# A change to a kernel

A Trainium2 kernel in raw Bass for eight cores. Each change is traced through the code before it is run; then its result is given, and at the end why.

## The inputs

From the reference program:

~~~python
kernel_name = 'mk_seq_postln_d1_jaxref_4096_dffe32'
def setup_inputs(seed: int = 0):
    np.random.seed(seed)
    _w = jnp.asarray
    def _L0_attn_setup():
        import jax, jax.numpy as jnp
        import numpy as np
        EMB_DIM = 4096
        N_HEADS = 32
        QKV_DIM = EMB_DIM // N_HEADS
        B, S = (4, 4096)
        key = jax.random.key(seed)
        ks = jax.random.split(key, 7)
        std = 1.0 / np.sqrt(EMB_DIM)
        x = jax.random.normal(ks[0], (B, S, EMB_DIM), dtype=jnp.float32)
        Wq = jax.random.normal(ks[1], (EMB_DIM, QKV_DIM, N_HEADS), dtype=jnp.float32) * std
        bq = jnp.zeros((QKV_DIM, N_HEADS), dtype=jnp.float32)
        Wk = jax.random.normal(ks[2], (EMB_DIM, QKV_DIM, 1), dtype=jnp.float32) * std
        bk = jnp.zeros((QKV_DIM, 1), dtype=jnp.float32)
        Wv = jax.random.normal(ks[3], (EMB_DIM, QKV_DIM, 1), dtype=jnp.float32) * std
        bv = jnp.zeros((QKV_DIM, 1), dtype=jnp.float32)
        return {'x': x, 'Wq': Wq, 'bq': bq, 'Wk': Wk, 'bk': bk, 'Wv': Wv, 'bv': bv}
    _L0_attn_in = _L0_attn_setup()
    def _L0_ffn_setup():
        import jax, jax.numpy as jnp
        import numpy as np
        SCALING = 32.0 / 16.0
        key = jax.random.key(seed)
        ks = jax.random.split(key, 7)
        B, T, D, O, R, E = (4, 2048, 4096, 4096, 16, 8)
        x = jax.random.normal(ks[0], (B, T, D), dtype=jnp.float32)
        base_W = jax.random.normal(ks[1], (O, D), dtype=jnp.float32) * D ** (-0.5)
        base_b = jax.random.normal(ks[2], (O,), dtype=jnp.float32) * 0.01
        router_W = jax.random.normal(ks[3], (2 * E - 1, D), dtype=jnp.float32) * D ** (-0.5)
        router_b = jax.random.normal(ks[4], (2 * E - 1,), dtype=jnp.float32) * 0.01
        A = jax.random.normal(ks[5], (E, R, D), dtype=jnp.float32) * D ** (-0.5)
        Bm = jax.random.normal(ks[6], (E, O, R), dtype=jnp.float32) * R ** (-0.5)
        assigned_idx = 0
        others = [i for i in range(E) if i != assigned_idx]
        expert_map = jnp.array([assigned_idx] * E + others, dtype=jnp.int32)
        return {'x': x, 'base_W': base_W, 'base_b': base_b, 'router_W': router_W, 'router_b': router_b, 'A': A, 'B': Bm, 'expert_map': expert_map}
    _L0_ffn_in = _L0_ffn_setup()
    _d = {
        "L0_attn_x": _L0_attn_in["x"],
        "L0_attn_Wq": _L0_attn_in["Wq"],
        "L0_attn_bq": _L0_attn_in["bq"],
        "L0_attn_Wk": _L0_attn_in["Wk"],
        "L0_attn_bk": _L0_attn_in["bk"],
        "L0_attn_Wv": _L0_attn_in["Wv"],
        "L0_attn_bv": _L0_attn_in["bv"],
        "L0_ffn_base_W": _L0_ffn_in["base_W"],
        "L0_ffn_base_b": _L0_ffn_in["base_b"],
        "L0_ffn_router_W": _L0_ffn_in["router_W"],
        "L0_ffn_router_b": _L0_ffn_in["router_b"],
        "L0_ffn_A": _L0_ffn_in["A"],
        "L0_ffn_B": _L0_ffn_in["B"],
        "L0_ffn_expert_map": _L0_ffn_in["expert_map"],
    }
    _x0 = _d["L0_attn_x"]
    _d["L0_attn_x"] = jax.random.normal(jax.random.fold_in(jax.random.key(seed), 1), (2, 8192, 4096), dtype=_x0.dtype)
    del _x0
    return _d
~~~

## The kernel

This version passes the check below. Parts that the changes do not touch are left out, as marked.

~~~python
from contextlib import ExitStack
import numpy as np
import ml_dtypes
import concourse.bass as bass
import concourse.mybir as mybir
from concourse.bass_utils import run_bass_kernel_spmd
F32 = mybir.dt.float32
BF16 = mybir.dt.bfloat16
I32 = mybir.dt.int32
AF = mybir.ActivationFunctionType
ALU = mybir.AluOpType
AX = mybir.AxisListType
NT = 2048
T = 16
NCH = 32
D = 4096
NHS = 16
HW = 256
SCALE_Q = 1.0 / float(np.sqrt(128.0))
EPS = 1e-5
NQP = 64
AHEAD = 7
SUMMED = 11
NSTEP = 8 * T
ZCOLS = 13 * HW
NJ = 6
def bf(a):
    return np.ascontiguousarray(a).astype(ml_dtypes.bfloat16)
class Sem:
    def __init__(self, nc, st, name):
        self.h = st.enter_context(nc.semaphore(name))
        self.n = 0
    def inc(self, instr, amount=1):
        instr.then_inc(self.h, amount)
        self.n += amount
        return self.n
class Ring:
    def __init__(self, nc, st, name, r):
        self.s = [Sem(nc, st, f"{name}{i}") for i in range(r)]
        self.r = r
        self.i = 0
    def issue(self, eng, out, in_):
        self.s[self.i % self.r].inc(eng.dma_start(out, in_), 16)
        self.i += 1
    def landed(self, eng, i):
        eng.wait_ge(self.s[i % self.r].h, 16 * (i // self.r + 1))
def ahead_order():
    order = [(0, 0), (0, 1), (1, 0), (1, 1)]
    for t in range(2, 12):
        order += [(0, t), (1, t)]
    assert len(order) == 24
    order += [(0, t) for t in range(12, 16)]
    order += [(1, t) for t in range(12, 16)]
    for h in range(2, AHEAD):
        order += [(h, t) for t in range(T)]
    return order
def gemm_mms(n):
    return 18 + n % 2
def beside_order():
    per = sum(gemm_mms(n) for n in range(NSTEP)) / NSTEP
    total = sum(gemm_mms(n) for n in range(NSTEP)) // NCH
    left = {h: list(range(T)) for h in range(AHEAD, 12)}
    order = []
    h = AHEAD
    for j in range(total):
        s0, s1 = j * NCH / per, (j + 1) * NCH / per
        raw = [t for t in left[h] if s1 <= 8 * (t + 1) + 1 and h < SUMMED]
        has = [t for t in left[h] if s0 >= 8 * (t + 1) + 6]
        t = max(raw) if raw else min(has)
        left[h].remove(t)
        order.append((h, t, not raw))
        if not left[h]:
            h += 1
    assert h == 11, h
    return order, left[11]
BESIDE, REST = beside_order()
JOBS = [("z", h, t, False) for h, t in ahead_order()]
NA = len(JOBS)
JOBS += [("z", h, t, o) for h, t, o in BESIDE]
NB = len(JOBS)
AFTER = [("z", 11, t, True) for t in REST[:4]]
AFTER += [("ar", None, 0, True), ("z", 11, REST[4], True), ("ar", None, 1, True),
          ("z", 11, REST[5], True), ("ar", None, 2, True), ("ar", None, 3, True)]
assert len(REST) == 6
for _t in range(T):
    AFTER.append(("d", 12, _t, True))
    if _t + 4 < T:
        AFTER.append(("ar", None, _t + 4, True))
JOBS += AFTER
NJOB = len(JOBS)
RAW = {(h, t): not o for kind, h, t, o in JOBS if kind == "z"}
FIRST, FINAL = {}, {}
RAWEND = {}
STORE = {}
BY_ACT, BY_DVE, BY_AR = {}, {}, {}
# ... lines 96 to 108 left out
NSTORE = len(STORE)
SLOT = {h: h % 2 for h in range(14)}
SLOT[14], SLOT[15] = 2, 0
TURN = {}
for _h in range(NHS):
    TURN[_h] = sum(1 for g in range(_h) if SLOT[g] == SLOT[_h])
START = np.concatenate([[0], np.cumsum([gemm_mms(n) for n in range(NSTEP)])]).tolist()
def done_step(k):
    e = (k - NA + 1) * NCH
    return next(n for n in range(NSTEP) if START[n + 1] >= e)
W_BEFORE = {2: 2, 3: 8, 4: 20, 5: 33, 6: 46}
V_AFTER = {7: 0, 15: 1, 28: 2, 31: 3}
NZA = 8
W_TILE = {h: (done_step(FINAL[h - 2]) + 2) // 8 + 1 for h in (9, 10, 11, 12)}
assert max(W_TILE.values()) < T, W_TILE
SUM_AT = {9: W_TILE[9] + 1, 10: W_TILE[10] + 1}
def row_home(t):
    return t if t < 6 else t - 6
SLOTS_U = (4, 9, 14, 19, 24, 29)
SLOTS_V = (10, 21)
PER = [0, 0, 7, 7, 7] + [8] * 9 + [3, 0]
assert sum(PER) == NJ * T
ROWS_AFTER = {0: [3], 1: [4], 2: [5], 3: [6], 4: [7], 5: [8], 6: [9, 10], 7: [11], 8: [12],
              9: [13], 10: [14], 11: [15]}
def build_program():
    nc = bass.Bass("TRN2", target_bir_lowering=False, dynamic_dma_scratch_size=4096)
    def dram(name, shape, dt=F32, kind="ExternalInput"):
        return nc.dram_tensor(name, shape, dt, kind=kind).ap()
# ... lines 137 to 162 left out
    iota_h = nc.inline_tensor(bf(np.tile(io.reshape(1, 120), (128, 1))), "c_iota")
    st = ExitStack()
    with st:
        st.enter_context(nc.allow_low_precision(reason="sums in float32, rounded once as stored"))
        mk = lambda name: Sem(nc, st, name)
        base0 = ((nc.sbuf_base + 31) // 32) * 32
        top = nc.sbuf_usable_end
        mem = {}
        def place(at, *what):
            for name, n, dt in what:
                sz = n * (2 if dt is BF16 else 4)
                mem[name] = nc.alloc_sbuf_tensor_at(name, [128, n], dt, offset=at)
                at += (sz + 31) // 32 * 32
            assert at <= top, (what[-1][0], at, top)
            return at
        at = place(base0, ("xT", T * D, BF16))
        wat = at
        at = place(at, ("w0", NCH * HW, BF16), ("w1", NCH * HW, BF16))
        at = place(at, ("wr", SUMMED * HW, BF16), ("std", T, F32), ("ep2", T, F32),
                   ("bn2", T * 54, F32), ("mv2", 2 * T, F32), ("ln2", T, F32), ("rs2", T, F32), ("nmn", T, F32),
                   ("nm2", T, F32))
        regQ = at
        at = place(regQ, ("qk", T * 256, BF16))
        place(regQ, *[(f"wqs{i}", 2048, BF16) for i in range(4)])
        regT = at
        at = place(regT + 8192, ("wqk", NCH * 258, BF16), ("wv", NCH * 128, BF16),
                   ("biasqk", 256, F32))
        regV = at
        at = place(regV, ("vT", NT, BF16))
        place(at, *[(f"za{i}", HW, BF16) for i in range(NZA)])
        at = place(at, *[(f"zo{i}", HW, BF16) for i in range(4)])
        b1 = place(regT, ("qe0", 2048, BF16), ("qe1", 2048, BF16), ("p0", 2048, BF16),
                   ("p1", 2048, BF16), ("dmask", 2048, BF16), ("vm0", 512, BF16),
                   ("vm1", 512, BF16), ("e0", 128, F32), ("ou0", 128, F32))
        wvat = regT + 8192 + NCH * 258 * 2
        assert b1 <= wvat
        b1 = place(wvat, *[(f"km{i}{x}", 128, BF16) for i in range(2) for x in range(2)],
                   ("qm0", 128, BF16), ("qm1", 128, BF16), ("nm", 128, BF16),
                   ("nmsw", 128, BF16), ("tq0", 128, BF16), ("tq1", 128, BF16))
        after_attention = b1
        place(b1, ("t1q", 128, F32))
        b1 = place(b1, ("e1", 128, F32), ("ou1", 128, F32), ("rc", 64, F32))
        place(b1, ("dmask0", 2048, BF16))
        b1 = place(b1, ("sq", 2048, BF16))
        assert b1 <= wvat + NCH * 128 * 2
        b1 = place(b1, ("onef", 128, F32), ("oneb", 128, BF16), ("sxb", 128, F32))
        assert b1 <= regV, (b1, regV)
        place(at, ("sr0", 512, BF16), ("sr1", 512, BF16), ("idm", 128, BF16), ("idf", 128, F32),
              ("sel", 6, F32), ("sxn", T, F32), ("var1", T, F32), ("lnv", T, F32),
              ("rst", T, F32), ("epsc", 1, F32), ("bvc", 1, F32), ("bqc", 1, F32),
              ("bqs", 32, F32), ("kmx", 1, F32), ("kmn", 1, F32))
        c1 = place(regT, ("btb", D, BF16), ("bb8", D, BF16))
        regC = c1
        c1 = place(regC, ("arw", NCH * 143, BF16))
        c1 = place(c1, ("ars0", 143, F32), ("ars1", 143, F32), ("ars2", 143, F32))
        assert c1 <= after_attention, (c1, after_attention)
        c2 = place(regV, ("rbb", 15, F32), ("iota", 120, BF16), ("emi", 15, I32), ("emf", 15, F32),
                   ("oh", 120, F32),
                   ("lg0", 15, F32), ("lg1", 15, F32), ("nmx0", 1, F32), ("nmx1", 1, F32),
                   ("er0", 15, F32), ("er1", 15, F32), ("sme0", 1, F32), ("sme1", 1, F32),
                   ("rcp", 1, F32), ("m8", 8, F32), ("rest", 15, F32), ("ps", 15, F32),
                   ("w8x", 120, F32), ("w8", 8, F32), ("hb0", 128, BF16), ("hb1", 128, BF16))
        assert c2 <= regV + 2 * NT, (c2, regV)
        place(regC, ("w2", NCH * HW, BF16))
        f1 = regC + NCH * HW * 2
        place(f1, ("tm0", 512, F32), ("tm1", 512, F32), *[(f"yo{i}", 512, F32) for i in range(3)])
        w2at = regC
        w12n = (w2at - (wat + NCH * HW * 2)) // 2 + NCH * HW
# ... lines 231 to 236 left out
        pS = [st.enter_context(nc.psum_tensor(f"pS{i}", [128, 1024], F32)).ap() for i in range(2)]
        pN = st.enter_context(nc.psum_tensor("pN", [128, 512], F32)).ap()
        pM = st.enter_context(nc.psum_tensor("pM", [128, 512], F32)).ap()
        pF = [st.enter_context(nc.psum_tensor(f"pF{i}", [128, 512], F32)).ap() for i in range(2)]
        pC = [pS[0][:, 0:512], pS[0][:, 512:1024], pS[1][:, 0:512], pS[1][:, 512:1024]]
        pV = [pN, pM]
        xT = m["xT"].rearrange("p (t c n) -> p t c n", t=T, c=NCH)
        W = [m[f"w{i}"].rearrange("p (c n) -> p c n", c=NCH) for i in range(3)]
        wqk = m["wqk"].rearrange("p (c n) -> p c n", c=NCH)
        wv = m["wv"].rearrange("p (c n) -> p c n", c=NCH)
        arw = m["arw"].rearrange("p (c n) -> p c n", c=NCH)
        qk = m["qk"].rearrange("p (t n) -> p t n", t=T)
        bn2 = m["bn2"].rearrange("p (t n) -> p t n", t=T)
        vT, WRt, idm, idf = m["vT"], m["wr"], m["idm"], m["idf"]
        QE = [m["qe0"], m["qe1"]]
        PB = [m["p0"], m["p1"]]
        KM = [[m["km00"], m["km01"]], [m["km10"], m["km11"]]]
        QM = [m["qm0"], m["qm1"]]
        low_, high_ = m["sel"][:, 0:1], m["sel"][:, 1:2]
        m4_ = [m["sel"][:, 2 + j:3 + j] for j in range(4)]
        def oT(t):
            return qk[:, t, 0:128]
        def hwT(t):
            return qk[:, t, 128:256]
        def slab(h, lo, hi):
            if h in (13, 14):
                return bass.AP(w12h, (h - 13) * (w12n - NCH * HW) + lo * HW,
                               [[w12n, 128], [HW, hi - lo], [1, HW]])
            return W[SLOT[h]][:, lo:hi, :]
        def w12(c):
            return bass.AP(w12h, c * HW, [[w12n, 128], [w12n - NCH * HW, 2], [1, HW]])
        s_id = mk("s_id"); s_idm = mk("s_idm"); s_bq = mk("s_bq"); s_bqr = mk("s_bqr"); s_bqp = mk("s_bqp")
        s_bqk = mk("s_bqk"); s_bv = mk("s_bv"); s_kv = mk("s_kv"); s_wv = mk("s_wv"); s_one = mk("s_one")
# ... lines 270 to 282 left out
        s_km = mk("s_km"); s_vm = mk("s_vm"); s_qx = mk("s_qx"); s_s = mk("s_s")
        s_ex = mk("s_ex"); s_nd = mk("s_nd"); s_xt = mk("s_xt"); s_tr = mk("s_tr")
        s_dv = mk("s_dv"); s_mn = mk("s_mn"); s_sx = mk("s_sx"); s_ot = mk("s_ot"); s_fold = mk("s_fold")
        s_sq = mk("s_sq"); s_vr = mk("s_vr"); s_vs = mk("s_vs"); s_lnv = mk("s_lnv")
        s_std = mk("s_std"); s_v = mk("s_v")
        s_ar = mk("s_ar"); s_bt = mk("s_bt"); s_c3 = mk("s_c3"); s_b8 = mk("s_b8")
# ... lines 289 to 295 left out
        def w_landed(eng, h, j):
            eng.wait_ge(s_w[SLOT[h]][j].h, 16 * (TURN[h] + 1))
        def evicted(eng, k):
            if k in BY_ACT:
                eng.wait_ge(s_ge.h, BY_ACT[k] + 1)
            elif k in BY_DVE:
                eng.wait_ge(s_gd.h, BY_DVE[k] + 1)
            else:
                eng.wait_ge(s_ga.h, BY_AR[k] + 1)
        def corr_jobs(t):
            return range(sum(PER[:t]), sum(PER[:t + 1]))
        with nc.Block() as blk:
            @blk.gpsimd
            def _(g):
                def load_w(h):
                    s = SLOT[h]
                    if h >= 2 and h != 14:
                        before = [x for x in range(h) if SLOT[x] == s][-1]
                        g.wait_ge(s_g.h, FINAL[before] + 1)
                        if before < SUMMED:
                            g.wait_ge(s_wr.h, 4 * (before + 1))
                    for j in range(4):
                        s_w[s][j].inc(g.dma_start(slab(h, 8 * j, 8 * j + 8),
                                                  wt_d[h, :, 8 * j:8 * j + 8, :]), 16)
# ... lines 320 to 346 left out
                def km(a):
                    if a >= 2:
                        g.wait_ge(s_s.h, 8 * (a - 1))
                    k_ = qk[:, a, 128:256]
                    s_km.inc(g.tensor_scalar(out=KM[a % 2][0], in0=k_, scalar1=low_, scalar2=high_,
                                             op0=ALU.mult, op1=ALU.add))
                    s_km.inc(g.tensor_scalar(out=KM[a % 2][1], in0=k_, scalar1=high_, scalar2=low_,
                                             op0=ALU.mult, op1=ALU.add))
# ... lines 355 to 368 left out
                def vm(H):
                    a, hf = H // 2, H % 2
                    if H >= 2:
                        g.wait_ge(s_nd.h, 4 * (H - 1))
                    dst = bass.AP(mem[f"vm{H % 2}"], 0, [[512, 128], [132, 4], [32, 4], [1, 4]])
                    src = vT[:, a * 128:a * 128 + 128].rearrange(
                        "p (g f s j) -> p f s g j", g=4, f=2, s=4)[:, hf]
                    s_vm.inc(g.tensor_copy(dst, src))
                vm(0)
                vm(1)
                for a in range(T):
# ... lines 380 to 382 left out
                    if a + 1 < T:
                        km(a + 1)
                        vm(2 * a + 2)
                        vm(2 * a + 3)
                g.wait_ge(s_nd.h, NSTEP)
                for half in range(2):
                    cs = slice(16 * half, 16 * half + 16)
# ... lines 390 to 409 left out
                def store_z(k):
                    kind, h, t, o = JOBS[k]
                    evicted(sy, k)
                    ring, zo = (r_za, f"za{k % NZA}") if k < NA else (r_z, f"zo{(STORE[k] - NA) % 4}")
                    ring.issue(sy, z_d[t * 128:t * 128 + 128, h * HW:h * HW + HW], m[zo])
# ... lines 415 to 442 left out
                def load_row(t):
                    if t < 6:
                        sy.wait_ge(s_vv.h, t + 1)
                    elif t < 12:
                        sy.wait_ge(s_y.h, 8 * (t - 6) + 8)
                    else:
                        sy.wait_ge(s_vv.h, t - 5)
                    r = slice(t * 128, t * 128 + 128)
                    s_row[t % 6][0].inc(sy.dma_start(rows[t][:, 0:1536], z_d[r, 0:1536]), 16)
                    s_row[t % 6][1].inc(sy.dma_start(rows[t][:, 1536:ZCOLS], z_d[r, 1536:ZCOLS]), 16)
# ... lines 453 to 479 left out
            def _(te):
                def mm(k, c):
                    kind, h, t, o = JOBS[k]
                    out = pF[k % 2]
                    if c == 0:
                        if k < 32 and t > 0:
                            te.wait_ge(s_x[t].h, 16)
                        if k >= 2:
                            evicted(te, k - 2)
                        if o:
                            te.wait_ge(s_fold.h, t + 1)
                        if kind == "ar" and t == 0:
                            te.wait_ge(s_ar.h, 32)
                    if k == 0 and c % 8 == 0:
                        te.wait_ge(s_x0[c // 8].h, 16)
                    if h is not None and k == FIRST[h]:
                        if c % 8 == 0:
                            w_landed(te, h, c // 8)
                        if c == 2 * h:
                            te.wait_ge(s_eye.h, h + 1)
                    if kind == "ar":
                        ins = te.matmul(out[:, 0:143], xT[:, t, c, :], arw[:, c, :],
                                        start=(c == 0), stop=(c == NCH - 1))
                        if c == NCH - 1:
                            s_g.inc(ins)
                        return
                    ins = te.matmul(out[:, 0:HW], xT[:, t, c, :], W[SLOT[h]][:, c, :],
                                    start=(c == 0), stop=(kind == "z" and c == NCH - 1))
                    if c < NCH - 1:
                        return
                    if kind == "d":
                        if t == 0:
                            te.wait_ge(s_bt.h, 16)
                        te.wait_ge(s_hte.h, t + 1)
                        ins = te.matmul(out[:, 0:HW], hwT(t), m["btb"][:, h * HW:h * HW + HW],
                                        start=False, stop=True)
                    s_g.inc(ins)
                def values(gq):
                    bank = pN if gq % 2 == 0 else pM
                    if gq == 0:
                        te.wait_ge(s_wv.h, 32)
                    if gq >= 2:
                        te.wait_ge(s_ve.h, gq - 1)
                    for c in range(NCH):
                        ins = te.matmul(bank.rearrange("p (t n) -> p t n", t=4), wv[:, c, :],
                                        xT[:, 4 * gq:4 * gq + 4, c, :],
                                        start=(c == 0), stop=(c == NCH - 1))
                    s_vq.inc(ins)
                for k in range(NA):
                    for c in range(NCH):
# ... lines 530 to 532 left out
                    if k == NA - 12:
                        te.wait_ge(s_bqr.h, 1)
                        te.wait_ge(s_id.h, 32)
                        te.wait_ge(s_ve.h, 4)
                        s_bqp.inc(te.matmul(pN[:, 0:128], m["biasqk"][:, 0:128], idf,
                                            start=True, stop=True))
                te.wait_ge(s_kv.h, 32)
                te.wait_ge(s_wqr.h, NQP)
                te.wait_ge(s_one.h, 1)
                for t in range(T):
                    if t >= 2:
                        te.wait_ge(s_qe.h, t - 1)
                    for c in range(NCH):
                        ins = te.matmul(pS[t % 2][:, 0:257], xT[:, t, c, :], wqk[:, c, 0:257],
                                        start=(c == 0), stop=(c == NCH - 1))
                    s_q.inc(ins)
                def scores(n):
                    a, hf, s = n // 8, (n // 4) % 2, n % 4
                    if s == 0:
                        te.wait_ge(s_km.h, 2 * a + 2)
                        te.wait_ge(s_qx.h, 2 * a + hf + 1)
                    if n >= 1:
                        te.wait_ge(s_ex.h, 2 * n)
                    else:
                        te.wait_ge(s_qe.h, T)
                    for g in range(4):
                        r = slice(32 * g, 32 * g + 32)
                        ins = te.matmul(pC[g], KM[a % 2][hf][r, :],
                                        QE[hf][r, s * 512:s * 512 + 512], start=True, stop=True)
                    s_s.inc(ins)
                def reduce_p(n):
                    H, s = n // 4, n % 4
                    te.wait_ge(s_ex.h, 2 * n + 2)
                    if s == 0:
                        te.wait_ge(s_vm.h, H + 1)
                        if H == 0:
                            te.wait_ge(s_pz.h, 6)
                            te.wait_ge(s_ve.h, 4)
                        else:
                            te.wait_ge(s_xt.h, H)
                    for g in range(4):
                        b = (s * 4 + g) * 32
                        ins = te.matmul(pN[32 * g:32 * g + 32, :], m[f"vm{H % 2}"][:, b:b + 32],
                                        PB[n % 2][:, g * 512:g * 512 + 512],
                                        start=(s == 0), stop=(s == 3))
                    s_nd.inc(ins)
                def turn_e(H):
                    te.wait_ge(s_xt.h, H + 1)
                    if H == 0:
                        te.wait_ge(s_id.h, 32)
                        te.wait_ge(s_ve.h, 4)
                    elif H % 2 == 0:
                        te.wait_ge(s_ot.h, H // 2)
                    elif H >= 3:
                        te.wait_ge(s_vs.h, H // 2)
                    else:
                        te.wait_ge(s_dv.h, 1)
                    s_tr.inc(te.transpose(pM[:, 0:128], m[f"e{H % 2}"], idf))
                def mean_o(a):
                    te.wait_ge(s_dv.h, 2 * a + 2)
                    te.wait_ge(s_sx.h, a + 1)
                    te.matmul(pM[:, 0:128], m["onef"], m[f"ou{a % 2}"], start=True, stop=False)
                    s_mn.inc(te.matmul(pM[:, 0:128], m["sxb"], idf, start=False, stop=True))
                def var_x(a, after):
                    te.wait_ge(s_sq.h, a + 1)
                    te.wait_ge(s_dv.h, after)
                    te.matmul(pM, m["oneb"], m["sr0"], start=True, stop=False)
                    s_vr.inc(te.matmul(pM, m["oneb"], m["sr1"], start=False, stop=True))
                def turn_h(t):
                    te.wait_ge(s_hw.h, t + 1)
                    if t >= 1:
                        te.wait_ge(s_hte.h, t)
                    else:
                        te.wait_ge(s_vs.h, T)
                    s_ht.inc(te.matmul(pM[:, 0:128], m[f"hb{t % 2}"], idm, start=True, stop=True))
                k, c = NA, 0
                for n in range(NSTEP):
                    a, i = n // 8, n % 8
                    scores(n)
                    if n >= 1 and n % 4 != 1:
                        reduce_p(n - 1)
                    for x in range(gemm_mms(n)):
                        if n % 4 == 1 and x == 8:
                            reduce_p(n - 1)
                        mm(k, c)
                        c += 1
                        if c == NCH:
                            k, c = k + 1, 0
                        if x == 9:
                            if i == 1 and a >= 1:
                                turn_e(2 * a - 1)
                            if i == 2 and a >= 1:
                                mean_o(a - 1)
                            if i == 5:
                                turn_e(2 * a)
                            if i == 0 and a >= 2:
                                var_x(a - 2, 2 * a - 1)
                assert k == NB and c == 0
                reduce_p(NSTEP - 1)
                for k in range(NB, NJOB):
                    kind, h, t, o = JOBS[k]
                    for c in range(NCH):
                        mm(k, c)
                        if k == NB and c == 8:
                            var_x(T - 2, 2 * T - 1)
                        if k == NB and c == 28:
                            turn_e(2 * T - 1)
                        if k == NB + 1 and c == 16:
                            mean_o(T - 1)
                        if k == NB + 5 and c == 24:
                            te.wait_ge(s_ot.h, T)
                            var_x(T - 1, 2 * T)
                        if k == FIRST[12] - 1 and c == 16:
                            turn_h(0)
                        if kind == "d" and t + 1 < T and c == 16:
                            turn_h(t + 1)
                def unit_u(t):
# ... lines 650 to 655 left out
                    for c in range(NCH):
                        if t == 0:
# ... lines 658 to 662 left out
                            if c == 28:
                                te.wait_ge(s_eye.h, 15)
                        te.matmul(out.rearrange("p (j n) -> p j n", j=2), xT[:, t, c, :], w12(c),
                                  start=(c == 0), stop=False)
                        if t >= 2 and c in SLOTS_U:
                            slot(t, SLOTS_U.index(c))
                    s_u.inc(te.matmul(out, hwT(t), m["btb"][:, 13 * HW:15 * HW],
                                      start=False, stop=True))
                def unit_v(t):
                    out = pV[t % 2][:, 0:HW]
# ... lines 673 to 678 left out
                    for c in range(NCH):
                        if t == 0:
                            if c % 8 == 0:
                                w_landed(te, 15, c // 8)
                            if c == 30:
                                te.wait_ge(s_eye.h, 16)
                        te.matmul(out, xT[:, t, c, :], W[0][:, c, :], start=(c == 0), stop=False)
                        if t >= 2 and c in SLOTS_V:
                            slot(t, len(SLOTS_U) + SLOTS_V.index(c))
                    s_vv.inc(te.matmul(out, hwT(t), m["btb"][:, 15 * HW:16 * HW],
                                       start=False, stop=True))
                def corr(i):
                    t, j = i // NJ, i % NJ
# ... lines 692 to 694 left out
                    else:
                        te.wait_ge(s_ex.h, 2 * NSTEP)
                    raw = [x for x in range(2) if RAW[(2 * j + x, t)]]
                    parts = [(0, 2, bool(raw))] if len(raw) != 1 else \
                        [(1 - raw[0], 2 - raw[0], False), (raw[0], raw[0] + 1, True)]
                    for x0, x1, fix in parts:
                        here = bank[:, x0 * HW:x1 * HW]
                        cols = slice(j * 512 + x0 * HW, j * 512 + x1 * HW)
                        ins = te.matmul(here, hwT(t), m["btb"][:, cols], start=True, stop=not fix)
                        if fix:
                            ins = te.matmul(here, oT(t), WRt[:, cols], start=False, stop=True)
                    s_c.inc(ins)
                def slot(t, q):
                    todo = corr_jobs(t)
                    if q < len(todo):
                        corr(todo[q])
# ... lines 711 to 719 left out
            def _(sc):
# ... lines 721 to 733 left out
                            r_z.landed(sc, i - 4)
                    s_ge.inc(sc.activation(zo, pF[k % 2][:, 0:HW], AF.Copy))
                def evict_v(gq):
                    if gq == 0:
                        sc.wait_ge(s_bv.h, 16)
                    sc.wait_ge(s_vq.h, gq + 1)
                    bank = pN if gq % 2 == 0 else pM
                    s_ve.inc(sc.activation(vT[:, gq * 512:gq * 512 + 512], bank, AF.Identity,
                                           bias=m["bvc"]))
                for k in range(NA):
                    evict_z(k)
                    if k in V_AFTER:
                        evict_v(V_AFTER[k])
                def expo(n):
                    sc.wait_ge(s_s.h, n + 1)
                    if n >= 2:
                        sc.wait_ge(s_nd.h, n - 1)
                    for x in range(2):
                        s_ex.inc(sc.activation(PB[n % 2][:, x * 1024:x * 1024 + 1024], pS[x],
                                               AF.Exp, scale=SCALE_Q))
                def deviation(a):
                    sc.wait_ge(s_vs.h, a + 1)
                    s_lnv.inc(sc.activation(m["lnv"][:, a:a + 1], m["var1"][:, a:a + 1], AF.Ln,
                                            bias=m["epsc"], scale=1.0 / D))
                    sc.wait_ge(s_lnv.h, a + 1)
                    s_std.inc(sc.activation(m["std"][:, a:a + 1], m["lnv"][:, a:a + 1], AF.Exp,
                                            scale=0.5))
                    s_std.inc(sc.activation(m["rst"][:, a:a + 1], m["lnv"][:, a:a + 1], AF.Exp,
                                            scale=-0.5))
                k = NA
                for n in range(NSTEP):
                    a, i = n // 8, n % 8
                    expo(n)
                    while k < NB and done_step(k) == n:
# ... lines 768 to 772 left out
                def router_exp(t):
                    sc.wait_ge(s_nmx.h, t + 1)
                    s_er.inc(sc.activation(m[f"er{t % 2}"], m[f"lg{t % 2}"], AF.Exp,
                                           bias=m[f"nmx{t % 2}"], accum_out=m[f"sme{t % 2}"]))
                def copy_h(t):
                    sc.wait_ge(s_ht.h, t + 1)
                    s_hte.inc(sc.activation(hwT(t), pM[:, 0:128], AF.Copy))
                deviation(T - 2)
                for k in range(NB, NJOB):
# ... lines 782 to 792 left out
                for t in range(T):
                    sc.wait_ge(s_mv.h, 2 * t + 2)
                    s_l2.inc(sc.activation(m["ln2"][:, t:t + 1], m["mv2"][:, 2 * t + 1:2 * t + 2],
                                           AF.Ln, bias=m["ep2"][:, t:t + 1]))
                    sc.wait_ge(s_l2.h, t + 1)
                    s_r2.inc(sc.activation(m["rs2"][:, t:t + 1], m["ln2"][:, t:t + 1], AF.Exp,
                                           scale=-0.5))
                    sc.wait_ge(s_r2.h, t + 1)
                    s_n2.inc(sc.activation(m["nm2"][:, t:t + 1], m["nmn"][:, t:t + 1], AF.Identity,
                                           scale=m["rs2"][:, t:t + 1]))
                    sc.wait_ge(s_n2.h, t + 1)
                    for q in range(8):
# ... lines 805 to 817 left out
                        s_y.inc(sc.activation(dst, rows[t][:, q * 512:q * 512 + 512], AF.Identity,
                                              bias=m["nm2"][:, t:t + 1],
                                              scale=m["rs2"][:, t:t + 1]))
            @blk.vector
            def _(v):
                def put(ins):
                    s_v.inc(ins)
                def own():
                    v.wait_ge(s_v.h, s_v.n)
                def eye(h):
                    w_landed(v, h, (2 * h) // 8)
                    if h == 0:
                        v.wait_ge(s_idm.h, 16)
                    if h in (13, 14):
                        at_ = bass.AP(w12h, (h - 13) * (w12n - NCH * HW) + 2 * h * HW,
                                      [[w12n, 128], [HW + 128, 2], [1, 128]])
                    else:
                        at_ = bass.AP(mem[f"w{SLOT[h]}"], 2 * h * HW,
                                      [[NCH * HW, 128], [HW + 128, 2], [1, 128]])
                    s_eye.inc(v.tensor_tensor(at_, at_, idm.unsqueeze(1).to_broadcast([128, 2, 128]),
                                              ALU.add))
                def sum_w(h, j):
                    if j == 0:
                        v.wait_ge(s_eye.h, h + 1)
                        for q in range(4):
                            w_landed(v, h, q)
                    src = W[SLOT[h]][:, :, 64 * j:64 * j + 64].rearrange("p c n -> p n c")
                    s_wr.inc(v.reduce_sum(WRt[:, h * HW + 64 * j:h * HW + 64 * j + 64], src,
                                          axis=AX.X))
# ... lines 847 to 872 left out
                    put(v.tensor_reduce(m["kmx"], k_, axis=AX.X, op=ALU.max, negate=True))
                    put(v.tensor_reduce(m["kmn"], k_, axis=AX.X, op=ALU.min, negate=True))
# ... lines 875 to 889 left out
                def expand(a, hf):
                    own()
                    if a == 1 and hf == 0:
                        v.wait_ge(s_c2.h, 32)
                    if a >= 1:
                        v.wait_ge(s_s.h, 8 * (a - 1) + 4 * hf + 4)
                    s_qx.inc(v.tensor_tensor(
                        QE[hf].rearrange("p (j d) -> p j d", j=16),
                        QM[hf].unsqueeze(1).to_broadcast([128, 16, 128]),
                        m["dmask" if a else "dmask0"].rearrange("p (j d) -> p j d", j=16),
                        ALU.mult))
                v.wait_ge(s_bqp.h, 1)
                put(v.tensor_copy(m["biasqk"][:, 0:128], pN[:, 0:128]))
                own()
                v.wait_ge(s_bqk.h, 16)
                v.wait_ge(s_id.h, 32)
                v.wait_ge(s_wqr.h, NQP)
                for t in range(T):
                    v.wait_ge(s_q.h, t + 1)
                    put(v.tensor_scalar(out=m["sxn"][:, t:t + 1], in0=pS[t % 2][:, 256:257],
                                        scalar1=-1.0 / D, scalar2=None, op0=ALU.mult))
                    s_qe.inc(v.tensor_tensor(qk[:, t, :], pS[t % 2][:, 0:256], m["biasqk"],
                                             ALU.add))
                    if t == 2:
                        eye(7)
# ... lines 915 to 930 left out
                def extract(H):
                    e = m[f"e{H % 2}"]
                    v.wait_ge(s_nd.h, 4 * H + 4)
                    put(v.tensor_scalar(out=e, in0=pN[:, 0:128], scalar1=m4_[0], scalar2=None,
                                        op0=ALU.mult))
                    for j in range(1, 4):
                        own()
                        ins = v.scalar_tensor_tensor(e, pN[:, j * 128:j * 128 + 128], m4_[j], e,
                                                     ALU.mult, ALU.add)
                        if j < 3:
                            put(ins)
                        else:
                            s_xt.inc(ins)
                def div(H):
                    a, hf = H // 2, H % 2
                    v.wait_ge(s_tr.h, H + 1)
                    both = pM[:, 0:128].rearrange("p (g c) -> p g c", g=4)
                    rc = m["rc"].rearrange("p (g c) -> p g c", g=4)
                    put(v.reciprocal(rc, both[:, :, 16:32]))
                    own()
                    ou = m[f"ou{a % 2}"].rearrange("p (g f c) -> p f g c", g=4, f=2)[:, hf]
                    s_dv.inc(v.tensor_tensor(ou, both[:, :, 0:16], rc, ALU.mult))
                    if hf == 0:
                        if a >= 1:
                            v.wait_ge(s_mn.h, a)
                        s_sx.inc(v.tensor_copy(m["sxb"],
                                               m["sxn"][:, a:a + 1].to_broadcast([128, 128])))
                def finish_o(a):
                    v.wait_ge(s_mn.h, a + 1)
                    s_ot.inc(v.tensor_tensor(oT(a), m[f"ou{a % 2}"], pM[:, 0:128], ALU.add))
                def fold(a):
                    v.wait_ge(s_ot.h, a + 1)
                    v.wait_ge(s_g.h, RAWEND[a] + 1)
                    s_fold.inc(v.tensor_tensor(xT[:, a, :, :], xT[:, a, :, :],
                                               oT(a).unsqueeze(1).to_broadcast([128, NCH, 128]),
                                               ALU.add))
                def squares(a):
                    v.wait_ge(s_fold.h, a + 1)
                    if a >= 1:
                        v.wait_ge(s_vs.h, a)
                    for half in range(2):
                        src = xT[:, a, 16 * half:16 * half + 16, :]
                        sq = m["sq"].rearrange("p (c n) -> p c n", c=16)
                        own()
                        put(v.tensor_tensor(sq, src, src, ALU.mult))
                        own()
                        put(v.tensor_tensor(m["sq"][:, 0:1024], m["sq"][:, 0:1024],
                                            m["sq"][:, 1024:2048], ALU.add))
                        own()
                        if a >= 1 and half == 0:
                            v.wait_ge(s_vr.h, a)
                        ins = v.tensor_tensor(m[f"sr{half}"], m["sq"][:, 0:512],
                                              m["sq"][:, 512:1024], ALU.add)
                        if half == 0:
                            put(ins)
                        else:
                            s_sq.inc(ins)
                    v.wait_ge(s_sq.h, a + 1)
                def variance(a):
                    v.wait_ge(s_vr.h, a + 1)
                    own()
                    s_vs.inc(v.scalar_tensor_tensor(
                        m["sq"][:, 0:512].rearrange("p (c n) -> p c n", c=4),
                        pM.rearrange("p (c n) -> p c n", c=4), 1.0,
                        idm.unsqueeze(1).to_broadcast([128, 4, 128]), ALU.mult, ALU.mult,
                        accum_out=m["var1"][:, a:a + 1]))
                    v.wait_ge(s_vs.h, a + 1)
                    put(v.tensor_scalar(out=m["ep2"][:, a:a + 1], in0=m["var1"][:, a:a + 1],
                                        scalar1=EPS / D, scalar2=EPS * EPS, op0=ALU.mult,
                                        op1=ALU.add))
                for a in range(T):
                    if a >= 1:
                        extract(2 * a - 1)
                    if a >= 2:
                        variance(a - 2)
                    if a >= 1:
                        expand(a, 1)
                    if a >= 1:
                        div(2 * a - 1)
                    if a + 1 < T:
                        prep(a + 1)
# ... lines 1012 to 1031 left out
                def gate_a(t):
                    k = next(x for x in BY_AR if JOBS[x][2] == t)
                    v.wait_ge(s_g.h, k + 1)
                    if t >= 2:
# ... lines 1036 to 1040 left out
                    put(v.scalar_tensor_tensor(m[f"lg{t % 2}"], ars[:, 128:143],
                                               m["rst"][:, t:t + 1], m["rbb"], ALU.mult, ALU.add))
                    own()
                    s_nmx.inc(v.reduce_max(m[f"nmx{t % 2}"], m[f"lg{t % 2}"], axis=AX.X,
                                           negate=True))
                def gate_b(t):
                    ars, er = m[f"ars{t % 3}"], m[f"er{t % 2}"]
                    v.wait_ge(s_er.h, t + 1)
                    own()
                    if t >= 1:
                        v.wait_ge(s_hw.h, t)
                    put(v.reciprocal(m["rcp"], m[f"sme{t % 2}"]))
                    put(v.max(m["m8"], er))
                    own()
                    put(v.match_replace(m["rest"], m["m8"], er, 0.0))
                    own()
                    put(v.tensor_tensor(m["ps"], er, m["rest"], ALU.subtract))
                    own()
                    put(v.tensor_tensor(m["w8x"].rearrange("p (e n) -> p e n", e=8),
                                        m["oh"].rearrange("p (e n) -> p e n", e=8),
                                        m["ps"].unsqueeze(1).to_broadcast([128, 8, 15]),
                                        ALU.mult))
                    own()
                    put(v.reduce_sum(m["w8"], m["w8x"].rearrange("p (e n) -> p e n", e=8),
                                     axis=AX.X))
# ... lines 1066 to 1117 left out
                def norm(t):
                    own()
                    s_mv.inc(v.bn_aggr(m["mv2"][:, 2 * t:2 * t + 2], bn2[:, t, :]))
                    v.wait_ge(s_mv.h, 2 * t + 1)
                    s_mv.inc(v.tensor_scalar(out=m["nmn"][:, t:t + 1], in0=m["mv2"][:, 2 * t:2 * t + 1],
                                             scalar1=-1.0, scalar2=None, op0=ALU.mult))
                def corr_a(i):
                    t, j = i // NJ, i % NJ
                    v.wait_ge(s_c.h, i + 1)
                    if i >= 2:
                        v.wait_ge(s_ca.h, i - 1)
                    s_ct.inc(v.scalar_tensor_tensor(m[f"tm{i % 2}"], m["bb8"][:, j * 512:j * 512 + 512],
                                                    m["std"][:, t:t + 1], pC[i % 4],
                                                    ALU.mult, ALU.add))
                def corr_b(i):
                    t, j = i // NJ, i % NJ
                    v.wait_ge(s_ca.h, i + 1)
                    put(v.bn_stats(bn2[:, t, 6 * j:6 * j + 6], rows[t][:, j * 512:j * 512 + 512]))
                def end_u(t):
                    v.wait_ge(s_u.h, t + 1)
                    dst = rows[t][:, 13 * HW:15 * HW]
                    s_ue.inc(v.scalar_tensor_tensor(dst, m["bb8"][:, 13 * HW:15 * HW],
                                                    m["std"][:, t:t + 1], pF[t % 2],
                                                    ALU.mult, ALU.add))
                    v.wait_ge(s_ue.h, t + 1)
                    put(v.bn_stats(bn2[:, t, 42:48], dst))
                def end_v(t):
                    v.wait_ge(s_vv.h, t + 1)
                    dst = rows[t][:, 15 * HW:16 * HW]
                    s_vve.inc(v.scalar_tensor_tensor(dst, m["bb8"][:, 15 * HW:16 * HW],
                                                     m["std"][:, t:t + 1], pV[t % 2][:, 0:HW],
                                                     ALU.mult, ALU.add))
                    v.wait_ge(s_vve.h, t + 1)
                    put(v.bn_stats(bn2[:, t, 48:54], dst))
                def home_free(t):
                    if t < 6:
                        v.wait_ge(s_vv.h, t + 1)
                    elif t < 12:
                        v.wait_ge(s_y.h, 8 * (t - 6) + 8)
                    else:
                        v.wait_ge(s_vv.h, t - 5)
# ... lines 1159 to 1225 left out
def kernel(**inputs):
    x, shared = _stage(inputs)
    nc = build_program()
    in_maps = []
    for c in range(8):
        xc = x[c * NT:(c + 1) * NT]
        xt = np.ascontiguousarray(xc.reshape(T, 128, 32, 128).transpose(0, 3, 2, 1))
        in_maps.append(dict(shared, xt=xt.reshape(T, 128, D)))
    res = run_bass_kernel_spmd(nc, in_maps, core_ids=list(range(8)))
    out = np.concatenate([np.asarray(res.results[c]["y"]) for c in range(8)], axis=0)
    out = out.reshape(16384, 32, 128).transpose(0, 2, 1)
    return np.ascontiguousarray(out).reshape(2, 8192, D).astype(np.float32)
~~~

## The check

Each version is built for the chip and then run in the instruction-level simulator with its race detector on. The run must end, and the outputs must be finite and agree with the reference within bounds. A version can fail by a data race, a semaphore race, a deadlock, NaN or inf, wrong values, a read of memory that it has not written, or a refusal by the build. The simulator fills memory that was never written with NaN and refuses most reads of bytes that still belong to an earlier tile.

## Change 1, to the kernel above

~~~diff
--- before.py
+++ after.py
@@ -54,16 +54,22 @@
     for h in range(2, AHEAD):
         order += [(h, t) for t in range(T)]
     return order
+STEP_MMS = (15, 20, 13, 22, 17, 20, 18, 23)
 def gemm_mms(n):
-    return 18 + n % 2
+    return STEP_MMS[n % 8]
 def beside_order():
-    per = sum(gemm_mms(n) for n in range(NSTEP)) / NSTEP
-    total = sum(gemm_mms(n) for n in range(NSTEP)) // NCH
+    starts = [0]
+    for n in range(NSTEP):
+        starts.append(starts[-1] + gemm_mms(n))
+    total = starts[-1] // NCH
+    def at(mms):
+        n = next((x for x in range(NSTEP) if starts[x + 1] > mms), NSTEP - 1)
+        return n + (mms - starts[n]) / gemm_mms(n)
     left = {h: list(range(T)) for h in range(AHEAD, 12)}
     order = []
     h = AHEAD
     for j in range(total):
-        s0, s1 = j * NCH / per, (j + 1) * NCH / per
+        s0, s1 = at(j * NCH), at((j + 1) * NCH)
         raw = [t for t in left[h] if s1 <= 8 * (t + 1) + 1 and h < SUMMED]
         has = [t for t in left[h] if s0 >= 8 * (t + 1) + 6]
         t = max(raw) if raw else min(has)
@@ -179,8 +185,10 @@
         wat = at
         at = place(at, ("w0", NCH * HW, BF16), ("w1", NCH * HW, BF16))
         at = place(at, ("wr", SUMMED * HW, BF16), ("std", T, F32), ("ep2", T, F32),
-                   ("bn2", T * 54, F32), ("mv2", 2 * T, F32), ("ln2", T, F32), ("rs2", T, F32), ("nmn", T, F32),
-                   ("nm2", T, F32))
+                   ("p2", 2048, BF16))
+        place(at - 4096, ("bqs", 32, F32))
+        place(at - 4096, ("bn2", T * 54, F32), ("mv2", 2 * T, F32), ("ln2", T, F32),
+              ("rs2", T, F32), ("nmn", T, F32), ("nm2", T, F32))
         regQ = at
         at = place(regQ, ("qk", T * 256, BF16))
         place(regQ, *[(f"wqs{i}", 2048, BF16) for i in range(4)])
@@ -207,10 +215,11 @@
         assert b1 <= wvat + NCH * 128 * 2
         b1 = place(b1, ("onef", 128, F32), ("oneb", 128, BF16), ("sxb", 128, F32))
         assert b1 <= regV, (b1, regV)
-        place(at, ("sr0", 512, BF16), ("sr1", 512, BF16), ("idm", 128, BF16), ("idf", 128, F32),
-              ("sel", 6, F32), ("sxn", T, F32), ("var1", T, F32), ("lnv", T, F32),
-              ("rst", T, F32), ("epsc", 1, F32), ("bvc", 1, F32), ("bqc", 1, F32),
-              ("bqs", 32, F32), ("kmx", 1, F32), ("kmn", 1, F32))
+        place(at, ("sr0", 512, BF16), ("sr1", 256, BF16), ("var1", T, F32), ("lnv", T, F32),
+              ("rst", T, F32))
+        place(at + 2048, ("idm", 128, BF16), ("idf", 128, F32),
+              ("sel", 6, F32), ("sxn", T, F32), ("epsc", 1, F32), ("bvc", 1, F32),
+              ("bqc", 1, F32), ("kmx", 1, F32), ("kmn", 1, F32))
         c1 = place(regT, ("btb", D, BF16), ("bb8", D, BF16))
         regC = c1
         c1 = place(regC, ("arw", NCH * 143, BF16))
@@ -249,7 +258,7 @@
         bn2 = m["bn2"].rearrange("p (t n) -> p t n", t=T)
         vT, WRt, idm, idf = m["vT"], m["wr"], m["idm"], m["idf"]
         QE = [m["qe0"], m["qe1"]]
-        PB = [m["p0"], m["p1"]]
+        PB = [m["p0"], m["p1"], m["p2"]]
         KM = [[m["km00"], m["km01"]], [m["km10"], m["km11"]]]
         QM = [m["qm0"], m["qm1"]]
         low_, high_ = m["sel"][:, 0:1], m["sel"][:, 1:2]
@@ -573,7 +582,7 @@
                     for g in range(4):
                         b = (s * 4 + g) * 32
                         ins = te.matmul(pN[32 * g:32 * g + 32, :], m[f"vm{H % 2}"][:, b:b + 32],
-                                        PB[n % 2][:, g * 512:g * 512 + 512],
+                                        PB[n % 3][:, g * 512:g * 512 + 512],
                                         start=(s == 0), stop=(s == 3))
                     s_nd.inc(ins)
                 def turn_e(H):
@@ -596,8 +605,10 @@
                 def var_x(a, after):
                     te.wait_ge(s_sq.h, a + 1)
                     te.wait_ge(s_dv.h, after)
-                    te.matmul(pM, m["oneb"], m["sr0"], start=True, stop=False)
-                    s_vr.inc(te.matmul(pM, m["oneb"], m["sr1"], start=False, stop=True))
+                    te.matmul(pM[:, 0:1], m["sr1"][:, 0:128], m["oneb"][:, 0:1],
+                              start=True, stop=False)
+                    s_vr.inc(te.matmul(pM[:, 0:1], m["sr1"][:, 128:256], m["oneb"][:, 0:1],
+                                       start=False, stop=True))
                 def turn_h(t):
                     te.wait_ge(s_hw.h, t + 1)
                     if t >= 1:
@@ -609,11 +620,10 @@
                 for n in range(NSTEP):
                     a, i = n // 8, n % 8
                     scores(n)
-                    if n >= 1 and n % 4 != 1:
+                    if n >= 2 and n % 2 == 0:
+                        reduce_p(n - 2)
                         reduce_p(n - 1)
                     for x in range(gemm_mms(n)):
-                        if n % 4 == 1 and x == 8:
-                            reduce_p(n - 1)
                         mm(k, c)
                         c += 1
                         if c == NCH:
@@ -628,6 +638,7 @@
                             if i == 0 and a >= 2:
                                 var_x(a - 2, 2 * a - 1)
                 assert k == NB and c == 0
+                reduce_p(NSTEP - 2)
                 reduce_p(NSTEP - 1)
                 for k in range(NB, NJOB):
                     kind, h, t, o = JOBS[k]
@@ -746,10 +757,10 @@
                         evict_v(V_AFTER[k])
                 def expo(n):
                     sc.wait_ge(s_s.h, n + 1)
-                    if n >= 2:
-                        sc.wait_ge(s_nd.h, n - 1)
+                    if n >= 3:
+                        sc.wait_ge(s_nd.h, n - 2)
                     for x in range(2):
-                        s_ex.inc(sc.activation(PB[n % 2][:, x * 1024:x * 1024 + 1024], pS[x],
+                        s_ex.inc(sc.activation(PB[n % 3][:, x * 1024:x * 1024 + 1024], pS[x],
                                                AF.Exp, scale=SCALE_Q))
                 def deviation(a):
                     sc.wait_ge(s_vs.h, a + 1)
@@ -968,32 +979,31 @@
                     v.wait_ge(s_fold.h, a + 1)
                     if a >= 1:
                         v.wait_ge(s_vs.h, a)
-                    for half in range(2):
-                        src = xT[:, a, 16 * half:16 * half + 16, :]
-                        sq = m["sq"].rearrange("p (c n) -> p c n", c=16)
+                    sq, half = m["sq"], m["sr0"]
+                    for i in range(2):
+                        src = xT[:, a, 16 * i:16 * i + 16, :]
                         own()
-                        put(v.tensor_tensor(sq, src, src, ALU.mult))
+                        put(v.tensor_tensor(sq.rearrange("p (c n) -> p c n", c=16), src, src,
+                                            ALU.mult))
                         own()
-                        put(v.tensor_tensor(m["sq"][:, 0:1024], m["sq"][:, 0:1024],
-                                            m["sq"][:, 1024:2048], ALU.add))
+                        put(v.tensor_tensor(sq[:, 0:1024], sq[:, 0:1024], sq[:, 1024:2048],
+                                            ALU.add))
                         own()
-                        if a >= 1 and half == 0:
-                            v.wait_ge(s_vr.h, a)
-                        ins = v.tensor_tensor(m[f"sr{half}"], m["sq"][:, 0:512],
-                                              m["sq"][:, 512:1024], ALU.add)
-                        if half == 0:
-                            put(ins)
+                        if i == 0:
+                            put(v.tensor_tensor(half, sq[:, 0:512], sq[:, 512:1024], ALU.add))
                         else:
-                            s_sq.inc(ins)
+                            put(v.tensor_tensor(sq[:, 0:512], sq[:, 0:512], sq[:, 512:1024],
+                                                ALU.add))
+                    own()
+                    put(v.tensor_tensor(half, half, sq[:, 0:512], ALU.add))
+                    own()
+                    if a >= 1:
+                        v.wait_ge(s_vr.h, a)
+                    s_sq.inc(v.tensor_tensor(m["sr1"], half[:, 0:256], half[:, 256:512], ALU.add))
                     v.wait_ge(s_sq.h, a + 1)
                 def variance(a):
                     v.wait_ge(s_vr.h, a + 1)
-                    own()
-                    s_vs.inc(v.scalar_tensor_tensor(
-                        m["sq"][:, 0:512].rearrange("p (c n) -> p c n", c=4),
-                        pM.rearrange("p (c n) -> p c n", c=4), 1.0,
-                        idm.unsqueeze(1).to_broadcast([128, 4, 128]), ALU.mult, ALU.mult,
-                        accum_out=m["var1"][:, a:a + 1]))
+                    s_vs.inc(v.tensor_copy(m["var1"][:, a:a + 1], pM[:, 0:1]))
                     v.wait_ge(s_vs.h, a + 1)
                     put(v.tensor_scalar(out=m["ep2"][:, a:a + 1], in0=m["var1"][:, a:a + 1],
                                         scalar1=EPS / D, scalar2=EPS * EPS, op0=ALU.mult,
~~~

### Trace

1. The hunks in order:
 - `gemm_mms` becomes an eight-step pattern, and `beside_order` gets an exact `at`.
 - `p2` (4096 B) is placed below regQ. `bqs` and then `bn2`…`nm2` are laid over it.
 - `sr1` shrinks to 256 columns. `var1`, `lnv` and `rst` move below `at + 2048`. `bqs` leaves that region.
 - `PB` gets three entries, indexed `n % 3` in `reduce_p` and `expo`.
 - `var_x` writes one column of pM.
 - The score loop reduces in pairs on even steps, and two reductions follow the loop.
 - `expo` waits on `n - 2`.
 - `squares` folds to 256 columns.
 - `variance` becomes a copy.

2. Matmul counts. 15+20+13+22+17+20+18+23 = 148 per eight steps, and the old 18/19 alternation also gave 148. The total is 16 × 148 = 2368 = 74 × 32, so `assert k == NB and c == 0` holds. The smallest step has 13 matmuls, so the `x == 9` hooks all run.

3. Can `beside_order` meet an empty `has`? Starts within a block are 0, 15, 35, 48, 70, 87, 107, 125.
 - Head 7: j=0 takes t=15, and so on down. j=13 (t=2) ends at 448 = 3·148+4, s1 = 24.27 ≤ 25, raw. j=14 has s1 = 26.08 > 17 and s0 = 24.27 ≥ 14, so it takes t=0. j=15 takes t=1 (26.08 ≥ 22).
 - Head 8: j=26 (t=5) ends at 46.94 ≤ 49, raw. j=27..31 take t=0..4, the last with s0 = 53.85 ≥ 46.
 - Head 9: raw down to t=8 (69.45 ≤ 73), then t=0..7, the last with 81.45 ≥ 70.
 - Head 10: raw down to t=11 (91.9 ≤ 97), then t=0..10, the last with 109.25 ≥ 94.
 - Head 11: t=0..9, the last with 126.5 ≥ 86.
 REST is 10..15, so `len(REST) == 6` and `h == 11` hold. Every choice is made.

4. `W_TILE` uses `done_step(FINAL[h-2])`. The finals end at 512, 1024, 1536 and 2048 matmuls, in steps 27, 55, 83 and 110. That gives 4, 8, 11 and 15, so `max < 16` holds. The old pattern gives the same four steps, so weight loads, `eye` and `sum_w` keep their places.

5. Does `fold(a)` still come before its dependents without a cycle? It waits `RAWEND[a] + 1`, jobs that end by step 8(a+1)+1. For t=2 that is step 24, four matmuls in. `mean_o(2)` is issued at step 26. The `o` jobs begin at 8(t+1)+6 or later, after the `mean_o` they depend on. No cycle appears there.

6. Reduction order. Step 2 reduces 0 and 1, step 4 reduces 2 and 3, step 126 reduces 124 and 125, and after the loop come 126 and 127. All 128 are done once, in order. The last of head H, 4H+3, is reduced at the start of step 4H+4, as before, so `extract(H)` with `s_nd` at 4H+4 is not delayed. The first of the next head moves from inside step 4H+5 to step 4H+6. It waits `s_xt` H+1, which `turn_e(H)` at step 4H+5 has already demanded, so no new wait stands earlier in the queue.

7. Can `expo` and TensorE lock? `scores(n+1)` needs `expo(n)`, which needs `s_nd >= n - 2`.
 - n=3: needs 1; step 2 has issued two.
 - n=64: scores(65) follows step 64, with reductions through 63, s_nd 64 ≥ 62.
 - n=65: scores(66) comes before step 66's reductions; step 64 gave s_nd 64 ≥ 63.
 - n=127: needs 125; step 126 gave 126.
 No cycle. PB[n%3] was last read by reduction n-3, whose increment makes `s_nd` n-2, exactly the wait. The reader waits `s_ex >= 2n + 2`.

8. ScalarE evictions: a step has at most 23 matmuls, so at most one job ends in it. Job k+2 starts 32 matmuls after job k ends, hence in a later step. ScalarE evicts k after expo(n) with nothing from step n+1 needed. The body of `evict_z` is partly left out.

9. Space. The over-laid group is bn2 3456 + mv2 128 + four of 64 = 3840 ≤ 4096. regQ rises by 4096 − 3840 = 256 B. The tail was 3392 B (2048 + 256 + 512 + 32 + 64·4 + 96 + 128 + 64) and is now 2048 + 1024 = 3072 B. The end falls by 64 B, so it fits. The lower part is 1024 + 512 + 192 = 1728 ≤ 2048. The `w12` step becomes 50816/2 = 25408 elements, below the 32768 that the Trainium skill's SBUF page says fails in the 16-bit step field.

10. p2 against bqs. Is bqs dead before expo(2)? Its reader is in left-out lines. The printed chain is `s_bqr` waited on by TensorE at `k == NA - 12`, long before the scores, and `s_s` before expo. VectorE also runs `own()` in `expand` before `s_qx`, which scores waits for. The exact read line is unseen, and nothing printed reads bqs later.

11. p2 against bn2. The last use of p2 is n=125. `extract(31)` on VectorE waits `s_nd` 128, and `bn_stats` belongs to the final phase after it. `ln2`, `rs2` and `nm2` on ScalarE come behind `s_mv`. `std` and `ep2`, written during attention, are outside p2.

12. var1, lnv and rst lie at bytes 1536–1728 above `at`. The za buffers start 2048 B below `at`, so za7 covers 1536–2048. Job 111 uses za7, so its store could still be reading. The old sr1 covered 1024–2048, the same bytes, and VectorE wrote it in `squares(0)`; the landing wait itself is in left-out lines. The new `var1` write follows `squares(0)` through `s_sq`, `s_vr` on the same engine, and lnv and rst follow `s_vs`. All are later than the old first write. idm, idf and sxn stay at 2048 or above, clear of za.

13. `squares`. Each 16-chunk half goes 2048 → 1024 → 512, the two halves add into sr0, and then 256 columns go to sr1. Every read of a prior result has `own()` before it. The in-place adds write the same addresses as in0. The sr0 reuse in the next tile follows the closing `s_sq` wait; sr1 reuse waits `s_vr >= a`. sr0 no longer has a TensorE reader, so its dropped wait is not missed. More bf16 rounding enters, but it is averaged over 256 terms per token.

14. `var_x`: stationary `sr1[:, 0:128]` is K=128 by M=128, moving `oneb[:, 0:1]`, output [128, 1]. Partition n gets the sum over partitions of column n, and the second matmul adds columns 128–255: the sum of squares of token n. The old diagonal of four chunks gave the same quantity. `start=True` clears bits over the bank, and no other group is open in pM there. `variance` reads only column 0, fp32, legal for VectorE. Its dropped `own()` guarded the sq write, which is gone. pM reuse stays behind `s_vs` in `turn_e` and `turn_h`.

15. Weighing: no fault was met in the printed lines. The riskiest new access is the expo write to p2 with its overlays. It is closed by `sc.wait_ge(s_nd.h, n - 2)` within the ring, by the `s_bqr` wait before it and by `extract(31)`'s wait after it. The remaining doubt is the unseen bqs reader and za landing wait. The forecast is a pass.

Verdict before the run: it passes the check (chance of passing: 86 in 100).

### Result

The version passed the check. It also gave the right result on a Trainium2 chip.

## Why change 1 passed

A near version read memory that it had not written, or went out of bounds:

~~~text
RuntimeError: Attempt to read data for sbuf tensor idm_107 (id: 70) accessed memory that's potentially conflicting with
  - za7_72 (line 180, 
~~~

From that version to this one:

~~~diff
--- before.py
+++ after.py
@@ -187,4 +187,5 @@
         at = place(at, ("wr", SUMMED * HW, BF16), ("std", T, F32), ("ep2", T, F32),
                    ("p2", 2048, BF16))
+        place(at - 4096, ("bqs", 32, F32))
         place(at - 4096, ("bn2", T * 54, F32), ("mv2", 2 * T, F32), ("ln2", T, F32),
               ("rs2", T, F32), ("nmn", T, F32), ("nm2", T, F32))
@@ -215,8 +216,9 @@
         b1 = place(b1, ("onef", 128, F32), ("oneb", 128, BF16), ("sxb", 128, F32))
         assert b1 <= regV, (b1, regV)
-        place(at, ("sr0", 512, BF16), ("sr1", 256, BF16), ("idm", 128, BF16), ("idf", 128, F32),
-              ("sel", 6, F32), ("sxn", T, F32), ("var1", T, F32), ("lnv", T, F32),
-              ("rst", T, F32), ("epsc", 1, F32), ("bvc", 1, F32), ("bqc", 1, F32),
-              ("bqs", 32, F32), ("kmx", 1, F32), ("kmn", 1, F32))
+        place(at, ("sr0", 512, BF16), ("sr1", 256, BF16), ("var1", T, F32), ("lnv", T, F32),
+              ("rst", T, F32))
+        place(at + 2048, ("idm", 128, BF16), ("idf", 128, F32),
+              ("sel", 6, F32), ("sxn", T, F32), ("epsc", 1, F32), ("bvc", 1, F32),
+              ("bqc", 1, F32), ("kmx", 1, F32), ("kmn", 1, F32))
         c1 = place(regT, ("btb", D, BF16), ("bb8", D, BF16))
         regC = c1
~~~

The place most easily broken is the tail after the `zo` buffers. `za0`–`za7` and `zo0`–`zo3` start at the same byte, and `at` stands after the four `zo`, 2048 B in, so `za4`–`za7` still cover `at` to `at + 2048`.

Before the change `sr0` and `sr1`, 1024 B each, filled exactly that stretch, and `idm` began at 2048. With `sr1` cut to 256 columns (512 B), a running placement puts `idm` at 1536, the first byte of `za7`. `idm` is loaded early, since `eye(0)` waits for `s_idm`, and is read through attention. The phase that fills `za` lies within that life.

The near version did this, and its message names `idm` and `za7`. Here `place(at + 2048, ("idm", 128, BF16), ...` lifts the long-lived constants clear. The gap below takes `var1`, `lnv` and `rst` (1536 to 1728), first written after `squares(0)`. `bqs` goes under `p2`. The deciding rule, that one byte cannot serve two live tiles, is the check's, shown by the message; the overlap follows from the code.

The three-slot ring holds because `expo` waits `s_nd.h, n - 2`, the increment of reduction n-3, the last reader of that slot.

The trace in hindsight. The forecast was right. Step 12 decided it: it put `za7` at 1536–2048 and kept `idm` at 2048 or above, which avoids the near version's fault, although step 15 called the p2 overlay riskiest. The recounts agree: 148 per eight steps, done steps 27, 55, 83 and 110, a tail of 3392 B going to 3072 B, and a step of 25408.



Step 10 (the reader of `bqs`), step 12 (the wait for the `za` stores) and step 8 (`evict_z`) rested on left-out lines. The pass settles these for the simulator, and the right chip result agrees.

To carry over. When a scratch buffer shrinks in a running placement, recompute the offset of each following buffer against every overlay starting earlier, and check that long-lived constants do not slide under one still in use.
